# A change to a kernel

A Trainium2 kernel in raw Bass. Each change is traced through the code before it is run; then its result is given, and at the end why.

## The inputs

The reference program's inputs, by name, type and shape:

~~~text
x: float32 [3125, 256]
src: int32 [50000]
dst: int32 [50000]
edge_weight: float32 [50000]
L0_gnn_eps: float32 [1]
L0_gnn_w1: float32 [256, 256]
L0_gnn_b1: float32 [256]
L0_gnn_w2: float32 [256, 256]
L0_gnn_b2: float32 [256]
L1_gnn_W: float32 [4, 256, 64]
L1_gnn_att: float32 [4, 128]
L2_gnn_W1: float32 [256, 256]
L2_gnn_att_src1: float32 [4, 64]
L2_gnn_att_dst1: float32 [4, 64]
L2_gnn_b1: float32 [256]
L2_gnn_W2: float32 [256, 64]
L2_gnn_att_src2: float32 [1, 64]
L2_gnn_att_dst2: float32 [1, 64]
L2_gnn_b2: float32 [64]
L2_gnn_Wf: float32 [64, 256]
L2_gnn_bf: float32 [256]
L3_gnn_wq: float32 [256, 256]
L3_gnn_bq: float32 [256]
L3_gnn_wk: float32 [256, 256]
L3_gnn_bk: float32 [256]
L3_gnn_wv: float32 [256, 256]
L3_gnn_bv: float32 [256]
L3_gnn_ws: float32 [256, 256]
L3_gnn_bs: float32 [256]
L3_gnn_we: float32 [1, 1]
L3_gnn_be: float32 [1]
L3_gnn_g1: float32 [256]
L3_gnn_b1: float32 [256]
L3_gnn_g2: float32 [256]
L3_gnn_b2: float32 [256]
L3_gnn_w_ff1: float32 [256, 512]
L3_gnn_b_ff1: float32 [512]
L3_gnn_w_ff2: float32 [512, 256]
L3_gnn_b_ff2: float32 [256]
~~~

## The kernel

This version passes the check below. Parts that the changes do not touch are left out, as marked.

~~~python
from contextlib import ExitStack
import numpy as np
import concourse.bass as bass
from concourse import mybir
F32 = mybir.dt.float32
I32 = mybir.dt.int32
U8 = mybir.dt.uint8
ALU = mybir.AluOpType
ACT = mybir.ActivationFunctionType
AX = mybir.AxisListType.X
DVE_ENGINE = (mybir.EngineType.DVE,)
PE_ENGINE = (mybir.EngineType.PE,)
P = 128
N, E, D = 3125, 50000, 256
KC = D // P
BLOCKS = -(-N // P)
# ... lines 17 to 19 left out
G = 4
EP = -(-TILES // G)
# ... lines 22 to 24 left out
STEPS = EP * G + BLOCKS - 1
SPARTS = STEPS // G
U = 16
ITERS = STEPS // U
HALF = U // 2
V = 5
VITERS = BLOCKS // V
HEADS, HID = 4, 64
FF = 2 * D
# ... lines 34 to 37 left out
ACCW = D + 2 * HEADS + 1
# ... lines 39 to 41 left out
        self.sem, self.base, total = sem, {}, 0
        for stage, n in totals.items():
            self.base[stage], total = total, total + n
    def at(self, stage, n):
        return self.base[stage] + n
def due(n):
    return not isinstance(n, int) or n > 0
# ... lines 49 to 53 left out
def flow(eng, iters, width, hops, peeled=1):
    blocks = iters * width
    def body(it):
        for v in range(width):
            for lag, work in hops:
                b = width * it + v - lag
                if not isinstance(b, int) or 0 <= b < blocks:
                    work(b, (v - lag) % width, it + (v - lag) // width)
    for it in range(peeled):
# ... lines 63 to 69 stand in the diff
    return isinstance(it, int) and it == 0
def build(nc, x, src, dst, edge_weight, L0_gnn_eps, L0_gnn_w1, L0_gnn_b1, L0_gnn_w2, L0_gnn_b2,
          L1_gnn_W, L1_gnn_att, L2_gnn_W1, L2_gnn_att_src1, L2_gnn_att_dst1, L2_gnn_b1, L2_gnn_W2,
# ... lines 73 to 77 left out
    with ctx:
# ... lines 79 to 88 left out
        ACC = sb("ACC", [P, BLOCKS, ACCW])
        Y = sb("Y", [P, BLOCKS, D])
# ... lines 91 to 94 left out
        nodeA = sb("nodeA", [P, BLOCKS, HEADS])
        nodeB = sb("nodeB", [P, BLOCKS, HEADS])
        nodeC = sb("nodeC", [P, BLOCKS, HEADS])
        rows = sb("rows", [P, U, D + 1])
# ... lines 99 to 104 left out
        LG = sb("LG", [P, STEPS, HEADS])
# ... lines 106 to 110 left out
        LT, FT, BT = (rowbuf[0:SPARTS, i, :].rearrange("p (h j) -> p h j", h=HEADS) for i in range(3))
# ... lines 112 to 122 left out
        inT = flat[:, 0:V * D].rearrange("p (v k n) -> p v k n", v=V, k=KC)
        hidT = flat[:, V * D:V * (D + FF)].rearrange("p (v m n) -> p v m n", v=V, m=FF // P)
        ZW = D + 2 * HEADS
        keys = flat[:, V * (D + FF):V * (2 * D + FF)].rearrange("p (v c) -> p v c", v=V)
        assert V * (2 * D + FF) <= 3 * HEADS * ROW
        midT = {"L0": hidT[:, :, KC:2 * KC, :], "L2b": hidT[:, :, KC:2 * KC, :],
                "L3": keys.rearrange("p v (k n) -> p v k n", k=KC)}
        values = hidT[:, :, 0:KC, :].rearrange("p v m n -> p v (m n)")
# ... lines 131 to 150 left out
        at = [0]
# ... lines 152 to 175 left out
        stat = sb("stat", [P, 3 * V, 6])
        moments = sb("moments", [P, 3 * V, 2])
# ... lines 178 to 192 left out
        w1, w2 = sb("w1", [P, KC, D]), sb("w2", [P, KC, D])
        wz1, wz2 = sb("wz1", [P, KC, ZW]), sb("wz2", [P, KC, ZW])
        wz3 = sb("wz3", [P, KC, HID + 2])
        wf = sb("wf", [HID, D])
        wq, wk = sb("wq", [P, KC, D]), sb("wk", [P, KC, D])
        wv, ws = sb("wv", [P, KC, D]), sb("ws", [P, KC, D])
        wff1, wff2 = sb("wff1", [P, KC, FF]), sb("wff2", [P, FF // P, D])
# ... lines 200 to 202 left out
        bias = {}
# ... lines 204 to 209 left out
        b1c = sb("b1c", [P, KC])
        bff1c = sb("bff1c", [P, FF // P])
        scal = sb("scal", [P, 3])
        PS = [ctx.enter_context(nc.psum_tensor(f"PS{i}", [P, 512], F32)) for i in range(8)]
# ... lines 214 to 235 left out
        WIDTH = {"L0": D, "L1": D, "L2a": D, "L2b": HID, "L3": D + 1}
        EXTRAS = {"L1": HEADS, "L2a": 2 * HEADS + 1, "L2b": 3}
# ... lines 238 to 245 left out
        INPUT, MIDDLE, TERM = 0, V, 2 * V
# ... lines 247 to 254 left out
        def at_block(buf, b):
            return buf[:, bass.ds(b, 1), :].rearrange("p o c -> p (o c)")
        def by_head(table, heads):
            return table[:, 0:BLOCKS * heads].rearrange("p (b h) -> p b h", h=heads)
        def load_blocks(eng, it):
            k = U * it
            _, values = nc.values_load_multi_w_load_instructions(
# ... lines 262 to 264 left out
        def signal(name, totals):
            return Signal(ctx.enter_context(nc.semaphore(name)), totals)
        def each_of(stages, n):
            return {s: n for s in stages}
# ... lines 269 to 274 left out
        DEEP = ["L0", "L2b", "L3"]
        NORMS = {"L0": ("mlp",), "L1": ("gat",), "L2b": ("self",), "L3": ("attended", "fed", "last")}
        NORM_PLACE = {n: V * i for names in NORMS.values() for i, n in enumerate(names)}
# ... lines 278 to 281 left out
        consts_made = signal("consts_made", {"setup": 7})
        setup_v = signal("setup_v", {"setup": 0})
# ... lines 284 to 289 stand in the diff
        onehot_made = signal("onehot_made", each_of(SUMMING, STEPS))
        row_scaled = signal("row_scaled", each_of(SCALED, STEPS))
        extras_put = signal("extras_put", each_of(SCALED, STEPS))
        step_summed = signal("step_summed", each_of(SUMMING, STEPS))
        sum_added = signal("sum_added", each_of(SUMMING, STEPS))
        spread_landed = [signal(f"spread_landed{i}", each_of(SOFTMAX, 16 * ITERS)) for i in range(4)]
        lowhot_made = signal("lowhot_made", each_of(GAT, CHUNKS))
# ... lines 297 to 301 left out
        parts_made = signal("parts_made", each_of(GAT, PARTS_AT))
        query_spread = signal("query_spread", {"L3": STEPS})
        logit_made = signal("logit_made", each_of(GAT, CHUNKS) | {"L3": STEPS})
        edges_stored = signal("edges_stored", {"setup": 16})
        softmax_v = signal("softmax_v", {s: MAXIMA_AT.get(s, SHIFTED_AT[s]) for s in SOFTMAX})
        softmax_p = signal("softmax_p", {s: 5 + len(back_columns(s)) for s in SOFTMAX})
        softmax_a = signal("softmax_a", {s: 2 + len(back_columns(s)) for s in SOFTMAX})
# ... lines 309 to 315 stand in the diff
        branch_made = signal("branch_made", each_of(DEEP, BLOCKS))
        middle_ready = signal("middle_ready", each_of(DEEP, BLOCKS))
        mid_turned = signal("mid_turned", each_of(DEEP, BLOCKS))
        mid_copied = signal("mid_copied", each_of(DEEP, BLOCKS))
        hidden_made = signal("hidden_made", each_of(("L0", "L3"), BLOCKS))
        hidden_acted = signal("hidden_acted", each_of(("L0", "L3"), BLOCKS))
        fed_made = signal("fed_made", {"L3": BLOCKS})
        fed_term_made = signal("fed_term_made", {"L3": BLOCKS})
        last_term_made = signal("last_term_made", {"L3": BLOCKS})
        projected = signal("projected", {"L0": BLOCKS, "L1": BLOCKS, "L2a": BLOCKS, "L2b": 3 * BLOCKS})
        projection_copied = signal("projection_copied", {"L0": BLOCKS, "L1": BLOCKS, "L2a": BLOCKS, "L2b": 3 * BLOCKS})
        norms_of = {}
        for layer, names in NORMS.items():
# ... lines 329 to 331 left out
        kept = signal("kept", each_of(("L0", "L1", "L2b", "L3"), BLOCKS))
# ... lines 333 to 336 left out
        PASSES = [(x, D, None, step_summed, "L0"), (t_z1, D, "L0", row_scaled, "L1"),
# ... lines 338 to 345 left out
        def _(pool):
# ... lines 347 to 352 left out
            def zero_sums(before, stage):
                before()
                nc.gpsimd.memset(ACC[:], 0.0).then_inc(sums_zeroed.sem, 1)
            def power(name):
                sig = norms_of[name]
                def work(b, v, r):
                    i = NORM_PLACE[name] + v
                    pool.wait_ge(sig["variance"].sem, sig["variance"].at(name, b + 1))
                    nc.gpsimd.tensor_tensor(rstd[:, i:i + 1], variance[:, i:i + 1], minus_half[:], ALU.pow)\
                        .then_inc(sig["rstd"].sem, 1)
                return work
            def mlp_term(b, v, r):
                if due(b - V + 1):
                    sig = norms_of["mlp"]["summed"]
                    pool.wait_ge(sig.sem, sig.at("mlp", b - V + 1))
                nc.gpsimd.tensor_tensor(rows[:, TERM + v, 0:D], at_block(X, b), bias["b2"][:], ALU.add)\
                    .then_inc(term_made.sem, 1)
# ... lines 370 to 375 stand in the diff
                nc.gpsimd.tensor_tensor(
                    at_block(ACC, b)[:, 0:D].rearrange("p (h f) -> p h f", h=HEADS),
                    at_block(ACC, b)[:, 0:D].rearrange("p (h f) -> p h f", h=HEADS),
                    at_block(nodeA, b).unsqueeze(2).to_broadcast([P, HEADS, HID]), ALU.mult).then_inc(term_made.sem, 1)
            def scale_loops(b, v, r):
                y = at_block(Y, b).rearrange("p (h f) -> p h f", h=HEADS)
                nc.gpsimd.tensor_tensor(y, y, at_block(nodeB, b).unsqueeze(2).to_broadcast([P, HEADS, HID]),
                                        ALU.mult).then_inc(term_made.sem, 1)
            def self_term(b, v, r):
                nc.gpsimd.tensor_tensor(at_block(X, b), at_block(X, b), bias["bf"][:], ALU.add)\
                    .then_inc(term_made.sem, 1)
            def attended_term(b, v, r):
                nc.gpsimd.tensor_tensor(at_block(Y, b), at_block(X, b), bias["bs"][:], ALU.add)\
# ... lines 389 to 394 stand in the diff
                pool.wait_ge(middle_ready.sem, middle_ready.at("L3", b + 1))
                if due(b - V + 1):
                    sig = norms_of["fed"]["summed"]
                    pool.wait_ge(sig.sem, sig.at("fed", b - V + 1))
                nc.gpsimd.tensor_tensor(rows[:, TERM + v, 0:D], rows[:, MIDDLE + v, 0:D], bias["bff2"][:], ALU.add)\
                    .then_inc(fed_term_made.sem, 1)
            def gather(g):
                table, width, writer, used, stage = PASSES[g]
                if writer:
                    for v in range(V):
                        pool.wait_ge(table_stored[v].sem, table_stored[v].at(writer, TABLE_LOOPS[writer]))
                    if writer in NORMS:
                        pool.wait_ge(kept.sem, kept.at(writer, BLOCKS))
                def body(it):
                    for j in range(U):
                        if j % HALF == 0:
                            if not is_first(it):
                                pool.wait_ge(used.sem, used.at(stage, U * it - U + j + HALF))
                            elif g:
                                _, _, _, before, before_stage = PASSES[g - 1]
                                pool.wait_ge(before.sem, before.at(before_stage, STEPS - U + j + HALF))
                            pool.wait_ge(indices_put.sem, 2 * ITERS * g + j // HALF + 1 + 2 * it)
                            pool.sem_inc(half_opened.sem, 1)
                        pool.indirect_dma_start(
                            out=rows[:, j, 0:width], out_offset=None, in_=table[:, :],
                            in_offset=bass.IndirectOffsetOnAxis(
                                ap=idx[:, j // HALF, j % HALF:j % HALF + 1], axis=0)).then_inc(row_landed[j].sem, 16)
                each(pool, ITERS, body)
            gather(0)
# ... lines 424 to 430 stand in the diff
            flow(pool, VITERS, V, [(0, scale_sums), (1, power("gat"))])
            sig = norms_of["gat"]["summed"]
            zero_sums(lambda: pool.wait_ge(sig.sem, sig.at("gat", BLOCKS)), "L2a")
            gather(2)
            pool.wait_ge(scales_made.sem, scales_made.at("L2a", SCALES["L2a"]))
# ... lines 436 to 447 stand in the diff
            for tile, vec in ((dstI, dst), (srcI, src), (wT, edge_weight)):
                sp.dma_start(tile[0:EFULL, :], vec[0:EFULL * ROW].rearrange("(p j) -> p j", j=ROW))\
# ... lines 450 to 461 left out
            def store(layer, parts, copies):
                def work(b, v, r):
                    sp.wait_ge(projection_copied.sem, projection_copied.at(layer, copies * (b + 1)))
                    for table, rows_of in parts:
                        sp.dma_start(table[bass.ds(b * P, P), :], rows_of(b, v)).then_inc(table_stored[v].sem, 16)
                flow(sp, VITERS, V, [(0, work)])
            def spread_edges(stage):
                def body(it):
                    for s in range(4):
                        c = 4 * it + s
                        if due(c - 3):
# ... lines 473 to 475 left out
                            sp.sem_inc(slot_opened.sem, 1)
# ... lines 477 to 491 left out
                sp.wait_ge(table_stored[v].sem, table_stored[v].at("L2b", TABLE_LOOPS["L2b"]))
            spread_edges("L3")
            def store_out(b, v, r):
                sp.wait_ge(kept.sem, kept.at("L3", b + 1))
                if isinstance(b, int) and b == FULL:
                    sp.dma_start(out[FULL * P:N, :], X[0:REST, FULL, :]).then_inc(out_stored.sem, 16)
                else:
                    sp.dma_start(out[bass.ds(b * P, P), :], at_block(X, b)).then_inc(out_stored.sem, 16)
# ... lines 500 to 502 left out
        def _(dve):
# ... lines 504 to 665 left out
                def body(it):
                    blocks = load_blocks(dve, it)
                    for j in range(U):
                        if j < U - 1:
                            prepare(it, j + 1)
                        elif not is_last(it, ITERS):
                            prepare(it + 1, 0)
                        add(U * it + j, j, blocks[j])
# ... lines 674 to 823 left out
            def scales(stage):
# ... lines 825 to 839 left out
                else:
# ... lines 841 to 860 left out
                    step(vec.tensor_tensor(A, A, C, ALU.mult))
                    step(vec.tensor_tensor(B, B, C, ALU.mult))
                settled()
                assert n[0] == SCALES[stage]
# ... lines 865 to 880 stand in the diff
                    dve.wait_ge(sig["rstd"].sem, sig["rstd"].at(name, b + 1))
                    vec.tensor_scalar(o(b, v), buf(b), moments[:, i, 0:1], rstd[:, i:i + 1], ALU.subtract, ALU.mult)\
                        .then_inc(done.sem, 1)
                return work
# ... lines 885 to 894 stand in the diff
                    dve.wait_ge(sig["centred"].sem, sig["centred"].at(name, b + 1))
                    dve.wait_ge(sig["rstd"].sem, sig["rstd"].at(name, b + 1))
                    vec.scalar_tensor_tensor(o(b, v), buf(b), rstd[:, i:i + 1], term(b), ALU.mult, ALU.add)\
                        .then_inc(done.sem, 1)
                return work
            def x_block(b, v=None):
                return at_block(X, b)
            def acc_block(b, v=None):
                return at_block(ACC, b)[:, 0:D]
            def row_at(place):
                return lambda b, v: rows[:, place + v, 0:D]
            def mlp_input(b, v, r):
                if due(b - V + 1):
                    dve.wait_ge(in_turned.sem, in_turned.at("L0", b - V + 1))
                vec.scalar_tensor_tensor(rows[:, INPUT + v, 0:D], at_block(X, b), onePeps[:], acc_block(b),
                                         ALU.mult, ALU.add).then_inc(input_ready.sem, 1)
            def mlp_sum(b, v, r):
                dve.wait_ge(branch_made.sem, branch_made.at("L0", b + 1))
                dve.wait_ge(term_made.sem, term_made.at("L0", b + 1))
                vec.tensor_tensor(acc_block(b), PS[4 + v % 2][:, 0:D], rows[:, TERM + v, 0:D], ALU.add)\
                    .then_inc(norms_of["mlp"]["summed"].sem, 1)
            def middle_free(layer):
                def work(b, v, r):
                    if due(b - V + 1):
                        dve.wait_ge(mid_turned.sem, mid_turned.at(layer, b - V + 1))
                        if layer == "L3":
                            dve.wait_ge(fed_term_made.sem, fed_term_made.at(layer, b - V + 1))
                        else:
                            dve.wait_ge(kept.sem, kept.at(layer, b - V + 1))
                return work
# ... lines 925 to 932 stand in the diff
            scales("L1")
            def gat_sum(b, v, r):
# ... lines 935 to 992 stand in the diff
            softmax("L3")
            sum_edges("L3")
            scales("L3")
# ... lines 996 to 1005 stand in the diff
                dve.wait_ge(fed_made.sem, fed_made.at("L3", b + 1))
                dve.wait_ge(fed_term_made.sem, fed_term_made.at("L3", b + 1))
                vec.tensor_tensor(acc_block(b), PS[6 + v % 2][:, 0:D], rows[:, TERM + v, 0:D], ALU.add)\
# ... lines 1009 to 1023 stand in the diff
            pe.wait_ge(setup_v.sem, STEP_GE_AT)
            for g in range(G):
                last = mm(PS[0][:, 0:STEPS], ones[0:EP, :], step_ge[:, g, :], start=g == 0, stop=g == G - 1)
            last.then_inc(setup_p.sem, 1)
            pe.wait_ge(setup_v.sem, EDGES_AT)
            for i, t in enumerate((srcT, dstT, wT)):
                for g in range(G):
                    last = mm(PS[1 + i][:, 0:STEPS], t[:, g * P:(g + 1) * P], pick[:, g, :],
                              start=g == 0, stop=g == G - 1)
            last.then_inc(setup_p.sem, 1)
            pe.wait_ge(setup_v.sem, DSTM_AT)
            for g in range(G):
                last = nc.tensor.transpose(PS[4][0:SPARTS, g * P:(g + 1) * P], dstM[:, g::G], ident[:])
            last.then_inc(setup_p.sem, 1)
# ... lines 1038 to 1044 left out
            for i in range(2):
                last = mm(PS[6][0:HEADS, i * SPARTS:(i + 1) * SPARTS], brk[:, i, :], ident[0:SPARTS, 0:SPARTS],
                          start=True, stop=True)
            last.then_inc(setup_p.sem, 1)
            pe.wait_ge(setup_v.sem, PLACES_AT)
            for bank, source in ((1, srcF), (3, dlocF)):
                for g in range(G):
                    last = nc.tensor.transpose(PS[bank][0:SPARTS, g * P:(g + 1) * P], source[:, g::G], ident[:])
            last.then_inc(setup_p.sem, 1)
            pe.wait_ge(setup_v.sem, SETUP_V)
            def sum_edges(stage):
                g = SUM_PASS[stage]
                cols = WIDTH[stage] + EXTRAS.get(stage, 0)
                def body(it):
# ... lines 1059 to 1137 left out
            def turned(layer, place, ready, signal, copied, bank, chunks=KC):
                def work(b, v, r):
                    pe.wait_ge(ready.sem, ready.at(layer, b + 1))
                    if due(b):
                        pe.wait_ge(copied.sem, copied.at(layer, b))
                    for k in range(chunks):
                        last = nc.tensor.transpose(PS[bank][:, k * P:(k + 1) * P],
                                                   rows[:, place + v, k * P:(k + 1) * P], ident[:])
                    last.then_inc(signal.sem, 1)
                return work
            def turned_input(layer, chunks=KC):
                return turned(layer, INPUT, input_ready, in_turned, in_copied, 0, chunks)
            def turned_middle(layer):
                return turned(layer, MIDDLE, middle_ready, mid_turned, mid_copied, 1)
            def product(b, v, bank, left, right, cols, signal):
                for k, (lhsT, rhs) in enumerate(zip(left, right)):
                    last = mm(PS[bank][:, 0:cols], lhsT, rhs, start=k == 0, stop=k == len(left) - 1)
                last.then_inc(signal.sem, 1)
            def projection(layer, source, copied, weights, cols):
                def work(b, v, r):
                    pe.wait_ge(copied.sem, copied.at(layer, b + 1))
                    if due(b - AGE[v] + 1):
                        pe.wait_ge(projection_copied.sem, projection_copied.at(layer, b - AGE[v] + 1))
                    product(b, v, 6 + v % 2, [source[:, v, k, :] for k in range(KC)],
                            [weights[:, k, 0:cols] for k in range(KC)], cols, projected)
                return work
            def hidden(layer, source, copied, weights, mids):
                def work(b, v, r):
                    pe.wait_ge(copied.sem, copied.at(layer, b + 1))
                    if due(b - AGE[v] + 1):
                        pe.wait_ge(hidden_acted.sem, hidden_acted.at(layer, b - AGE[v] + 1))
                    for m in range(mids):
                        for k in range(KC):
                            last = mm(PS[2 + v % 2][:, m * P:(m + 1) * P], weights[:, k, m * P:(m + 1) * P],
                                      source[:, v, k, :], start=k == 0, stop=k == KC - 1)
                    last.then_inc(hidden_made.sem, 1)
                return work
            def from_hidden(layer, weights, mids, bank, added, signal):
                sig = norms_of[added]["summed"]
                def work(b, v, r):
                    pe.wait_ge(hidden_acted.sem, hidden_acted.at(layer, b + 1))
                    if due(b - AGE[v] + 1):
                        pe.wait_ge(sig.sem, sig.at(added, b - AGE[v] + 1))
                    product(b, v, bank + v % 2, [hidT[:, v, m, :] for m in range(mids)],
                            [weights[:, m, :] for m in range(mids)], D, signal)
                return work
            def branch(layer, left, right, bank, banks, added):
                sig = norms_of[added]["summed"]
                def work(b, v, r):
                    age = AGE[v] if banks == 2 else 1
                    pe.wait_ge(in_copied.sem, in_copied.at(layer, b + 1))
                    if due(b - age + 1):
                        pe.wait_ge(sig.sem, sig.at(added, b - age + 1))
                    product(b, v, bank + v % banks, left(v), right, D, branch_made)
                return work
            def queries_keys_values(b, v, r):
                pe.wait_ge(mid_copied.sem, mid_copied.at("L2b", b + 1))
                for i, w in enumerate((wq, wk, wv)):
                    if due(3 * b + i - 4):
                        pe.wait_ge(projection_copied.sem, projection_copied.at("L2b", 3 * b + i - 4))
                    for k in range(KC):
                        last = mm(PS[3 + (3 * v + i) % 5][:, 0:D], midT["L2b"][:, v, k, :], w[:, k, :],
                                  start=k == 0, stop=k == KC - 1)
                    last.then_inc(projected.sem, 1)
            def sums_done(stage):
# ... lines 1203 to 1213 stand in the diff
            sum_edges("L1")
            sums_done("L1")
            flow(pe, VITERS, V, [(0, turned_input("L1")), (1, projection("L1", inT, in_copied, wz2, ZW))])
            pe.wait_ge(projection_copied.sem, projection_copied.at("L1", BLOCKS))
# ... lines 1218 to 1221 left out
            flow(pe, VITERS, V, [(0, turned_input("L2a")), (1, projection("L2a", inT, in_copied, wz3, HID + 2))])
            pe.wait_ge(projection_copied.sem, projection_copied.at("L2a", BLOCKS))
            logits_gat("L2b")
# ... lines 1225 to 1244 stand in the diff
            def put_indices(k, half):
                cols = bass.ds(k, HALF)
                sc.activation(idx[:, half, :], srcK[:, cols], ACT.Copy).then_inc(indices_put.sem, 1)
# ... lines 1248 to 1250 left out
            def edge_loop(g, per_step):
                def body(it):
                    for j in range(U):
                        if per_step:
                            per_step(it, j)
                        if j % HALF == HALF - 1:
                            for i in range(j + 1 - HALF, j + 1):
                                landed(act, g, it, i)
                            put_indices(U * it + U + j + 1 - HALF, j // HALF)
                each(act, ITERS, body)
            def sum_edges(stage):
# ... lines 1262 to 1264 left out
                width, extra = WIDTH[stage], EXTRAS[stage]
# ... lines 1266 to 1273 left out
            def logits_gat(stage):
# ... lines 1275 to 1281 left out
                def body(it):
# ... lines 1283 to 1312 left out
            def copied(layer, o, turned_by, signal, used, bank, chunks=KC, width=P):
                def work(b, v, r):
                    act.wait_ge(turned_by.sem, turned_by.at(layer, b + 1))
                    if due(b - V + 1):
                        used(b - V + 1)
                    sc.activation(o[0:width, v, 0:chunks, :], PS[bank][0:width, 0:chunks * P]
                                  .rearrange("p (k n) -> p k n", k=chunks), ACT.Copy).then_inc(signal.sem, 1)
                return work
            def copied_input(layer, used, chunks=KC, width=P):
                return copied(layer, inT, in_turned, in_copied, used, 0, chunks, width)
            def copied_middle(layer, used):
                return copied(layer, midT[layer], mid_turned, mid_copied, used, 1)
            def activate(layer, mids, func, biases, used):
                def work(b, v, r):
                    act.wait_ge(hidden_made.sem, hidden_made.at(layer, b + 1))
                    if due(b - V + 1):
                        act.wait_ge(used.sem, used.at(layer, b - V + 1))
                    for m in range(mids):
                        last = sc.activation(hidT[:, v, m, :], PS[2 + v % 2][:, m * P:(m + 1) * P], func, bias=biases[:, m:m + 1])
                    last.then_inc(hidden_acted.sem, 1)
                return work
            def copy_out(layer, cols, tabs):
                h = (cols - tabs) // 2
                def work(b, v, r):
                    act.wait_ge(projected.sem, projected.at(layer, b + 1))
                    bank = PS[6 + v % 2]
                    sc.activation(at_block(by_head(tabS, h), b), bank[:, tabs:tabs + h], ACT.Copy)
                    sc.activation(at_block(by_head(tabD, h), b), bank[:, tabs + h:cols], ACT.Copy)
                    sc.activation(at_block(Y, b)[:, 0:tabs], bank[:, 0:tabs], ACT.Copy).then_inc(projection_copied.sem, 1)
                return work
            def scales(stage):
                heads = HEADS_OF[stage]
                act.wait_ge(scales_made.sem, scales_made.at(stage, 7))
                for t in (nodeA, nodeB):
                    sc.activation(t[:, :, 0:heads], t[:, :, 0:heads], ACT.Exp).then_inc(scales_exp.sem, 1)
            def keep_input(b, v, r):
# ... lines 1349 to 1355 stand in the diff
            def stage_input(b, v, r):
                if due(b - V + 1):
                    act.wait_ge(in_turned.sem, in_turned.at("L3", b - V + 1))
                sc.activation(rows[:, INPUT + v, 0:D], at_block(X, b), ACT.Copy).then_inc(input_ready.sem, 1)
            def by(signal, layer, times=1):
                return lambda n: act.wait_ge(signal.sem, signal.at(layer, times * n))
# ... lines 1362 to 1374 stand in the diff
            scales("L2a")
            flow(act, VITERS, V, [(0, clip), (1, copied_input("L2a", by(projected, "L2a"))), (2, copy_out("L2a", HID + 2, HID))])
            logits_gat("L2b")
            softmax("L2b")
# ... lines 1379 to 1392 stand in the diff
          "L3_gnn_wk", "L3_gnn_bk", "L3_gnn_wv", "L3_gnn_bv", "L3_gnn_ws", "L3_gnn_bs", "L3_gnn_we", "L3_gnn_be",
          "L3_gnn_g1", "L3_gnn_b1", "L3_gnn_g2", "L3_gnn_b2", "L3_gnn_w_ff1", "L3_gnn_b_ff1", "L3_gnn_w_ff2",
# ... lines 1395 to 1408 left out
~~~

## The check

Each version is built for the chip and then run in the instruction-level simulator with its race detector on. The run must end, and the outputs must be finite and agree with the reference within bounds. A version can fail by a data race, a semaphore race, a deadlock, NaN or inf, wrong values, a read of memory that it has not written, or a refusal by the build. The simulator fills memory that was never written with NaN and refuses most reads of bytes that still belong to an earlier tile.

## Change 1, to the kernel above

~~~diff
--- before.py
+++ after.py
@@ -63,7 +63,10 @@
         body(it)
     with eng.Fori(peeled, iters) as it:
         body(it)
-    body(iters)
+    most = max(lag for lag, _ in hops)
+    assert most <= width * peeled
+    for it in range(iters, iters + -(-most // width)):
+        body(it)
 def is_last(it, iters):
     return isinstance(it, int) and it == iters - 1
 def is_first(it):
@@ -284,6 +287,8 @@
         setup_p = signal("setup_p", {"setup": 0})
         indices_put = signal("indices_put", {"all": 0})
         slot_opened = signal("slot_opened", {"all": 0})
+        wait_carried = signal("wait_carried", {"all": 0})
+        pool_wait_carried = signal("pool_wait_carried", {"all": 0})
         half_opened = signal("half_opened", {"all": 0})
         row_landed = [signal(f"row_landed{j}", {"all": 0}) for j in range(U)]
         sums_zeroed = signal("sums_zeroed", each_of(SUMMING, 1))
@@ -309,7 +314,9 @@
         scales_made = signal("scales_made", SCALES)
         scales_exp = signal("scales_exp", each_of(("L2a", "L2b"), 2))
         term_made = signal("term_made", each_of(LAYERS, BLOCKS))
-        combined = signal("combined", {"L2a": 3 * BLOCKS, "L2b": 2 * BLOCKS, "L3": BLOCKS})
+        sums_scaled = signal("sums_scaled", each_of(("L2a", "L2b", "L3"), BLOCKS))
+        loop_added = signal("loop_added", each_of(("L2a", "L2b"), BLOCKS))
+        bias_added = signal("bias_added", {"L2a": BLOCKS})
         input_ready = signal("input_ready", each_of(LAYERS, BLOCKS))
         in_turned = signal("in_turned", each_of(LAYERS, BLOCKS))
         in_copied = signal("in_copied", each_of(LAYERS, BLOCKS))
@@ -370,6 +377,7 @@
             def keep(layer):
                 def work(b, v, r):
                     pool.wait_ge(middle_ready.sem, middle_ready.at(layer, b + 1))
+                    pool.sem_inc(pool_wait_carried.sem, 1)
                     nc.gpsimd.tensor_copy(at_block(X, b), rows[:, MIDDLE + v, 0:D]).then_inc(kept.sem, 1)
                 return work
             def scale_sums(b, v, r):
@@ -389,6 +397,7 @@
                     .then_inc(term_made.sem, 1)
             def last_term(b, v, r):
                 pool.wait_ge(input_ready.sem, input_ready.at("L3", b + 1))
+                pool.sem_inc(pool_wait_carried.sem, 1)
                 nc.gpsimd.tensor_tensor(at_block(X, b), at_block(X, b), bias["h2"][:], ALU.add)\
                     .then_inc(last_term_made.sem, 1)
             def fed_term(b, v, r):
@@ -424,7 +433,7 @@
             pool.wait_ge(sum_added.sem, sum_added.at("L0", STEPS))
             pool.wait_ge(features_in.sem, 32)
             pool.wait_ge(weights_in.sem, 16 * len(weight_loads))
-            flow(pool, VITERS, V, [(0, mlp_term), (2, power("mlp")), (2, keep("L0"))], 2)
+            flow(pool, VITERS, V, [(0, mlp_term), (3, power("mlp")), (5, keep("L0"))], 2)
             zero_sums(lambda: pool.wait_ge(input_ready.sem, input_ready.at("L0", BLOCKS)), "L1")
             gather(1)
             pool.wait_ge(scales_made.sem, scales_made.at("L1", SCALES["L1"]))
@@ -436,12 +445,12 @@
             flow(pool, VITERS, V, [(0, scale_loops)])
             zero_sums(lambda: pool.wait_ge(input_ready.sem, input_ready.at("L2a", BLOCKS)), "L2b")
             gather(3)
-            flow(pool, VITERS, V, [(0, self_term), (2, power("self")), (2, keep("L2b"))])
+            flow(pool, VITERS, V, [(0, self_term), (2, power("self")), (4, keep("L2b"))])
             gather(4)
             gather(5)
             pool.wait_ge(sum_added.sem, sum_added.at("L3", STEPS))
-            flow(pool, VITERS, V, [(0, attended_term), (1, last_term), (2, power("attended")), (2, fed_term),
-                                   (4, power("fed")), (4, power("last"))], 2)
+            flow(pool, VITERS, V, [(0, attended_term), (1, power("attended")), (5, power("fed")), (6, power("last")),
+                                   (1, last_term), (2, fed_term)], 2)
         @block.sync
         def _(sp):
             sp.wait_ge(edges_padded.sem, edges_padded.at("setup", 1))
@@ -865,16 +874,27 @@
             def statistics(name, buf):
                 sig = norms_of[name]
                 def work(b, v, r):
+                    dve.wait_ge(sig["summed"].sem, sig["summed"].at(name, b + 1))
+                    dve.sem_inc(wait_carried.sem, 1)
+                    vec.bn_stats(stat[:, NORM_PLACE[name] + v, :], buf(b)).then_inc(sig["stats"].sem, 1)
+                return work
+            def mean_variance(name):
+                sig = norms_of[name]
+                def work(b, v, r):
                     i = NORM_PLACE[name] + v
-                    dve.wait_ge(sig["summed"].sem, sig["summed"].at(name, b + 1))
-                    vec.bn_stats(stat[:, i, :], buf(b)).then_inc(sig["stats"].sem, 1)
                     dve.wait_ge(sig["stats"].sem, sig["stats"].at(name, b + 1))
+                    dve.sem_inc(wait_carried.sem, 1)
                     vec.bn_aggr(moments[:, i, :], stat[:, i, :]).then_inc(sig["moments"].sem, 1)
+                return work
+            def add_eps(name):
+                sig = norms_of[name]
+                def work(b, v, r):
+                    i = NORM_PLACE[name] + v
                     dve.wait_ge(sig["moments"].sem, sig["moments"].at(name, b + 1))
                     vec.tensor_scalar(variance[:, i:i + 1], moments[:, i, 1:2], EPS, None, ALU.add)\
                         .then_inc(sig["variance"].sem, 1)
                 return work
-            def apply(name, buf, o, done, layer):
+            def apply(name, buf, o, done):
                 sig = norms_of[name]
                 def work(b, v, r):
                     i = NORM_PLACE[name] + v
@@ -885,10 +905,11 @@
             def centre(name, buf, gain):
                 sig = norms_of[name]
                 def work(b, v, r):
+                    dve.wait_ge(sig["moments"].sem, sig["moments"].at(name, b + 1))
                     vec.scalar_tensor_tensor(buf(b), buf(b), moments[:, NORM_PLACE[name] + v, 0:1], gain[:],
                                              ALU.subtract, ALU.mult).then_inc(sig["centred"].sem, 1)
                 return work
-            def finish(name, buf, term, o, done, layer):
+            def finish(name, buf, term, o, done):
                 sig = norms_of[name]
                 def work(b, v, r):
                     i = NORM_PLACE[name] + v
@@ -925,8 +946,9 @@
             sum_edges("L0")
             dve.wait_ge(sum_added.sem, sum_added.at("L0", STEPS))
             dve.wait_ge(features_in.sem, 32)
-            flow(dve, VITERS, V, [(0, mlp_input), (2, mlp_sum), (2, statistics("mlp", acc_block)), (2, middle_free("L0")),
-                                  (2, apply("mlp", acc_block, row_at(MIDDLE), middle_ready, "L0"))], 2)
+            flow(dve, VITERS, V, [(3, mlp_sum), (3, statistics("mlp", acc_block)), (4, middle_free("L0")),
+                                  (4, apply("mlp", acc_block, row_at(MIDDLE), middle_ready)),
+                                  (3, mean_variance("mlp")), (0, mlp_input), (3, add_eps("mlp"))], 2)
             logits_gat("L1")
             softmax("L1")
             sum_edges("L1")
@@ -935,58 +957,68 @@
                 dve.wait_ge(term_made.sem, term_made.at("L1", b + 1))
                 vec.tensor_tensor(at_block(X, b), at_block(X, b), acc_block(b), ALU.add)\
                     .then_inc(norms_of["gat"]["summed"].sem, 1)
-            def input_free(layer, extra=None):
-                def work(b, v, r):
-                    if due(b - V + 1):
-                        dve.wait_ge(in_turned.sem, in_turned.at(layer, b - V + 1))
-                        if layer == "L1":
-                            dve.wait_ge(kept.sem, kept.at(layer, b - V + 1))
-                return work
-            flow(dve, VITERS, V, [(0, gat_sum), (0, statistics("gat", x_block)), (1, input_free("L1")),
-                                  (1, apply("gat", x_block, row_at(INPUT), input_ready, "L1"))])
+            def input_free(b, v, r):
+                if due(b - V + 1):
+                    dve.wait_ge(in_turned.sem, in_turned.at("L1", b - V + 1))
+                    dve.wait_ge(kept.sem, kept.at("L1", b - V + 1))
+            flow(dve, VITERS, V, [(0, gat_sum), (0, statistics("gat", x_block)), (1, input_free),
+                                  (1, apply("gat", x_block, row_at(INPUT), input_ready)),
+                                  (0, mean_variance("gat")), (0, add_eps("gat"))])
             logits_gat("L2a")
             softmax("L2a")
             sum_edges("L2a")
             scales("L2a")
-            def self_combine(b, v, r):
-                a = acc_block(b)
-                ah = a.rearrange("p (h f) -> p h f", h=HEADS)
+            def self_scale(b, v, r):
+                ah = acc_block(b).rearrange("p (h f) -> p h f", h=HEADS)
                 vec.tensor_tensor(ah, ah, at_block(nodeA, b).unsqueeze(2).to_broadcast([P, HEADS, HID]), ALU.mult)\
-                    .then_inc(combined.sem, 1)
-                dve.wait_ge(combined.sem, combined.at("L2a", 3 * b + 1))
+                    .then_inc(sums_scaled.sem, 1)
+            def self_add(b, v, r):
+                dve.wait_ge(sums_scaled.sem, sums_scaled.at("L2a", b + 1))
                 dve.wait_ge(term_made.sem, term_made.at("L2a", b + 1))
-                vec.tensor_tensor(a, a, at_block(Y, b), ALU.add).then_inc(combined.sem, 1)
-                dve.wait_ge(combined.sem, combined.at("L2a", 3 * b + 2))
-                vec.tensor_tensor(a, a, bias["b3"][:], ALU.add).then_inc(combined.sem, 1)
-            flow(dve, VITERS, V, [(0, self_combine)])
+                vec.tensor_tensor(acc_block(b), acc_block(b), at_block(Y, b), ALU.add).then_inc(loop_added.sem, 1)
+            def self_bias(b, v, r):
+                dve.wait_ge(loop_added.sem, loop_added.at("L2a", b + 1))
+                vec.tensor_tensor(acc_block(b), acc_block(b), bias["b3"][:], ALU.add).then_inc(bias_added.sem, 1)
+            flow(dve, VITERS, V, [(0, self_scale), (1, self_bias), (0, self_add)])
             logits_gat("L2b")
             softmax("L2b")
             sum_edges("L2b")
             scales("L2b")
-            def self_combine_out(b, v, r):
-                a, y = at_block(ACC, b)[:, 0:HID], at_block(Y, b)[:, 0:HID]
-                vec.tensor_scalar(a, a, at_block(nodeA, b)[:, 0:1], None, ALU.mult).then_inc(combined.sem, 1)
-                dve.wait_ge(combined.sem, combined.at("L2b", 2 * b + 1))
-                vec.scalar_tensor_tensor(a, y, at_block(nodeB, b)[:, 0:1], a, ALU.mult, ALU.add).then_inc(combined.sem, 1)
-                dve.wait_ge(combined.sem, combined.at("L2b", 2 * b + 2))
+            def sums_block(b):
+                return at_block(ACC, b)[:, 0:HID]
+            def out_scale(b, v, r):
+                vec.tensor_scalar(sums_block(b), sums_block(b), at_block(nodeA, b)[:, 0:1], None, ALU.mult)\
+                    .then_inc(sums_scaled.sem, 1)
+            def out_add(b, v, r):
+                dve.wait_ge(sums_scaled.sem, sums_scaled.at("L2b", b + 1))
+                vec.scalar_tensor_tensor(sums_block(b), at_block(Y, b)[:, 0:HID], at_block(nodeB, b)[:, 0:1], sums_block(b),
+                                         ALU.mult, ALU.add).then_inc(loop_added.sem, 1)
+            def out_bias(b, v, r):
+                dve.wait_ge(loop_added.sem, loop_added.at("L2b", b + 1))
                 if due(b - V + 1):
                     dve.wait_ge(in_turned.sem, in_turned.at("L2b", b - V + 1))
-                vec.tensor_tensor(rows[:, INPUT + v, 0:HID], a, bias["b4"][:], ALU.add).then_inc(input_ready.sem, 1)
+                vec.tensor_tensor(rows[:, INPUT + v, 0:HID], sums_block(b), bias["b4"][:], ALU.add)\
+                    .then_inc(input_ready.sem, 1)
             def self_sum(b, v, r):
                 dve.wait_ge(branch_made.sem, branch_made.at("L2b", b + 1))
                 dve.wait_ge(term_made.sem, term_made.at("L2b", b + 1))
                 vec.tensor_tensor(acc_block(b), PS[2][:, 0:D], at_block(X, b), ALU.add)\
                     .then_inc(norms_of["self"]["summed"].sem, 1)
-            def add_biases(b, v, r):
-                for i, (w, o) in enumerate((("bq", at_block(Y, b)), ("bk", keys[:, v, :]), ("bv", values[:, v, :]))):
+            def add_bias(i, w, o):
+                def work(b, v, r):
                     dve.wait_ge(projected.sem, projected.at("L2b", 3 * b + i + 1))
                     if i == 1 and due(b - V + 1):
                         dve.wait_ge(table_stored[v].sem, table_stored[v].at("L2b", 32 * r))
-                    vec.tensor_tensor(o, PS[3 + (3 * v + i) % 5][:, 0:D], bias[w][:], ALU.add)\
+                    vec.tensor_tensor(o(b, v), PS[3 + (3 * v + i) % 5][:, 0:D], bias[w][:], ALU.add)\
                         .then_inc(projection_copied.sem, 1)
-            flow(dve, VITERS, V, [(0, self_combine_out), (3, add_biases), (1, self_sum), (1, statistics("self", acc_block)),
-                                  (1, middle_free("L2b")),
-                                  (1, apply("self", acc_block, row_at(MIDDLE), middle_ready, "L2b"))])
+                return work
+            flow(dve, VITERS, V, [(2, self_sum), (6, add_bias(0, "bq", lambda b, v: at_block(Y, b))),
+                                  (2, statistics("self", acc_block)),
+                                  (6, add_bias(1, "bk", lambda b, v: keys[:, v, :])),
+                                  (0, out_scale), (2, mean_variance("self")),
+                                  (6, add_bias(2, "bv", lambda b, v: values[:, v, :])),
+                                  (2, add_eps("self")), (0, out_add), (3, middle_free("L2b")),
+                                  (3, apply("self", acc_block, row_at(MIDDLE), middle_ready)), (0, out_bias)], 2)
             for v in range(V):
                 dve.wait_ge(table_stored[v].sem, table_stored[v].at("L2b", TABLE_LOOPS["L2b"]))
             logits_dot("L3")
@@ -996,10 +1028,10 @@
             def attended(b, v, r):
                 dve.wait_ge(term_made.sem, term_made.at("L3", b + 1))
                 vec.scalar_tensor_tensor(acc_block(b), acc_block(b), at_block(nodeA, b)[:, 0:1], at_block(Y, b),
-                                         ALU.mult, ALU.add).then_inc(combined.sem, 1)
+                                         ALU.mult, ALU.add).then_inc(sums_scaled.sem, 1)
             def attended_sum(b, v, r):
                 dve.wait_ge(branch_made.sem, branch_made.at("L3", b + 1))
-                dve.wait_ge(combined.sem, combined.at("L3", b + 1))
+                dve.wait_ge(sums_scaled.sem, sums_scaled.at("L3", b + 1))
                 vec.tensor_tensor(acc_block(b), PS[4 + v % 2][:, 0:D], acc_block(b), ALU.add)\
                     .then_inc(norms_of["attended"]["summed"].sem, 1)
             def fed_sum(b, v, r):
@@ -1009,15 +1041,16 @@
                     .then_inc(norms_of["fed"]["summed"].sem, 1)
             def last_term_ready(b, v, r):
                 dve.wait_ge(last_term_made.sem, last_term_made.at("L3", b + 1))
-            flow(dve, VITERS, V, [(0, attended),
-                                  (1, attended_sum), (1, statistics("attended", acc_block)),
-                                  (1, centre("attended", acc_block, bias["g1"])), (1, middle_free("L3")),
-                                  (1, finish("attended", acc_block, lambda b: bias["h1"][:], row_at(MIDDLE), middle_ready, "L3")),
-                                  (3, fed_sum), (3, statistics("fed", acc_block)),
-                                  (3, centre("fed", acc_block, bias["g2"])), (3, last_term_ready),
-                                  (3, finish("fed", acc_block, x_block, acc_block, norms_of["last"]["summed"], "L3")),
-                                  (3, statistics("last", acc_block)),
-                                  (3, apply("last", acc_block, x_block, kept, "L3"))], 2)
+            flow(dve, VITERS, V, [(1, attended_sum), (5, fed_sum), (1, statistics("attended", acc_block)),
+                                  (5, statistics("fed", acc_block)), (6, statistics("last", acc_block)),
+                                  (1, mean_variance("attended")), (5, mean_variance("fed")), (6, mean_variance("last")),
+                                  (1, add_eps("attended")), (5, add_eps("fed")), (6, add_eps("last")),
+                                  (1, centre("attended", acc_block, bias["g1"])), (5, centre("fed", acc_block, bias["g2"])),
+                                  (1, middle_free("L3")),
+                                  (1, finish("attended", acc_block, lambda b: bias["h1"][:], row_at(MIDDLE), middle_ready)),
+                                  (0, attended), (5, last_term_ready),
+                                  (5, finish("fed", acc_block, x_block, acc_block, norms_of["last"]["summed"])),
+                                  (6, apply("last", acc_block, x_block, kept))], 2)
         @block.tensor
         def _(pe):
             mm = nc.tensor.matmul
@@ -1203,11 +1236,10 @@
                 pe.wait_ge(sum_added.sem, sum_added.at(stage, STEPS))
             sum_edges("L0")
             sums_done("L0")
-            flow(pe, VITERS, V, [(0, turned_input("L0")),
-                                 (3, projection("L0", midT["L0"], mid_copied, wz1, ZW)),
-                                 (1, from_hidden("L0", w2, KC, 4, "mlp", branch_made)),
-                                 (0, hidden("L0", inT, in_copied, w1, KC)),
-                                 (2, turned_middle("L0"))], 2)
+            flow(pe, VITERS, V, [(0, turned_input("L0")), (1, hidden("L0", inT, in_copied, w1, KC)),
+                                 (2, from_hidden("L0", w2, KC, 4, "mlp", branch_made)),
+                                 (5, projection("L0", midT["L0"], mid_copied, wz1, ZW)),
+                                 (4, turned_middle("L0"))], 2)
             pe.wait_ge(projection_copied.sem, projection_copied.at("L0", BLOCKS))
             logits_gat("L1")
             softmax("L1")
@@ -1225,20 +1257,19 @@
             softmax("L2b")
             sum_edges("L2b")
             sums_done("L2b")
-            flow(pe, VITERS, V, [(0, turned_input("L2b", 1)), (3, queries_keys_values),
-                                 (0, branch("L2b", lambda v: [inT[0:HID, v, 0, :]], [wf[:]], 2, 1, "self")),
-                                 (1, turned_middle("L2b"))])
+            flow(pe, VITERS, V, [(0, turned_input("L2b", 1)),
+                                 (1, branch("L2b", lambda v: [inT[0:HID, v, 0, :]], [wf[:]], 2, 1, "self")),
+                                 (5, queries_keys_values), (4, turned_middle("L2b"))])
             pe.wait_ge(projection_copied.sem, projection_copied.at("L2b", 3 * BLOCKS))
             logits_dot("L3")
             softmax("L3")
             sum_edges("L3")
             sums_done("L3")
-            flow(pe, VITERS, V, [(0, turned_input("L3")),
-                                 (2, hidden("L3", midT["L3"], mid_copied, wff1, FF // P)),
-                                 (0, branch("L3", lambda v: [inT[:, v, k, :] for k in range(KC)],
+            flow(pe, VITERS, V, [(0, turned_input("L3")), (3, turned_middle("L3")),
+                                 (4, hidden("L3", midT["L3"], mid_copied, wff1, FF // P)),
+                                 (1, branch("L3", lambda v: [inT[:, v, k, :] for k in range(KC)],
                                             [ws[:, k, :] for k in range(KC)], 4, 2, "attended")),
-                                 (1, turned_middle("L3")),
-                                 (2, from_hidden("L3", wff2, FF // P, 6, "fed", fed_made))], 2)
+                                 (5, from_hidden("L3", wff2, FF // P, 6, "fed", fed_made))], 2)
         @block.scalar
         def _(act):
             sc = nc.scalar
@@ -1349,7 +1380,7 @@
                 act.wait_ge(input_ready.sem, input_ready.at("L1", b + 1))
                 sc.activation(at_block(X, b), rows[:, INPUT + v, 0:D], ACT.Copy).then_inc(kept.sem, 1)
             def clip(b, v, r):
-                act.wait_ge(combined.sem, combined.at("L2a", 3 * b + 3))
+                act.wait_ge(bias_added.sem, bias_added.at("L2a", b + 1))
                 if due(b - V + 1):
                     act.wait_ge(in_turned.sem, in_turned.at("L2a", b - V + 1))
                 sc.activation(rows[:, INPUT + v, 0:D], at_block(ACC, b)[:, 0:D], ACT.Relu).then_inc(input_ready.sem, 1)
@@ -1362,13 +1393,13 @@
             edge_loop(0, None)
             act.wait_ge(edges_stored.sem, 16)
             act.wait_ge(weights_in.sem, 16 * len(weight_loads))
-            flow(act, VITERS, V, [(0, copied_input("L0", by(hidden_made, "L0"))), (3, copy_out("L0", ZW, D)),
-                                  (0, activate("L0", KC, ACT.Relu, b1c, branch_made)),
-                                  (2, copied_middle("L0", by(projected, "L0")))], 2)
+            flow(act, VITERS, V, [(0, copied_input("L0", by(hidden_made, "L0"))),
+                                  (1, activate("L0", KC, ACT.Relu, b1c, branch_made)), (5, copy_out("L0", ZW, D)),
+                                  (4, copied_middle("L0", by(projected, "L0")))], 2)
             logits_gat("L1")
             softmax("L1")
             sum_edges("L1")
-            flow(act, VITERS, V, [(0, keep_input), (0, copied_input("L1", by(projected, "L1"))), (1, copy_out("L1", ZW, D))])
+            flow(act, VITERS, V, [(0, copied_input("L1", by(projected, "L1"))), (1, keep_input), (1, copy_out("L1", ZW, D))])
             logits_gat("L2a")
             softmax("L2a")
             sum_edges("L2a")
@@ -1379,14 +1410,14 @@
             sum_edges("L2b")
             scales("L2b")
             flow(act, VITERS, V, [(0, copied_input("L2b", by(branch_made, "L2b"), 1, HID)),
-                                  (1, copied_middle("L2b", by(projected, "L2b", 3)))])
+                                  (4, copied_middle("L2b", by(projected, "L2b", 3)))])
             edge_loop(LOGIT_PASS["L3"], None)
             softmax("L3")
             sum_edges("L3")
             act.wait_ge(sum_added.sem, sum_added.at("L3", STEPS))
             flow(act, VITERS, V, [(0, stage_input), (1, copied_input("L3", by(branch_made, "L3"))),
-                                  (3, activate("L3", FF // P, ACT.Gelu_apprx_tanh, bff1c, fed_made)),
-                                  (2, copied_middle("L3", by(hidden_made, "L3")))], 2)
+                                  (4, copied_middle("L3", by(hidden_made, "L3"))),
+                                  (5, activate("L3", FF // P, ACT.Gelu_apprx_tanh, bff1c, fed_made))], 2)
 INPUTS = ["x", "src", "dst", "edge_weight", "L0_gnn_eps", "L0_gnn_w1", "L0_gnn_b1", "L0_gnn_w2", "L0_gnn_b2",
           "L1_gnn_W", "L1_gnn_att", "L2_gnn_W1", "L2_gnn_att_src1", "L2_gnn_att_dst1", "L2_gnn_b1", "L2_gnn_W2",
           "L2_gnn_att_src2", "L2_gnn_att_dst2", "L2_gnn_b2", "L2_gnn_Wf", "L2_gnn_bf", "L3_gnn_wq", "L3_gnn_bq",
~~~

### Trace

1. The diff, hunk by hunk.
- `flow`: the single `body(iters)` becomes ceil(most/width) tail bodies, plus `assert most <= width * peeled`.
- Signals: `wait_carried` and `pool_wait_carried` are new. `combined` splits into `sums_scaled`, `loop_added`, `bias_added`.
- Pool: `sem_inc` after the wait in `keep` and `last_term`; new lags for L0, L2b and L3 (`rows` MIDDLE/TERM, X, `rstd`).
- DVE: `statistics` splits into `statistics`, `mean_variance`, `add_eps` (`stat`, `moments`, `variance`); `centre` gains a moments wait; `apply` and `finish` lose an argument.
- DVE flows L0, L1, L2a, L2b, L3: split work and new lags (ACC, X, Y, INPUT, MIDDLE, keys, values, PS2 to PS7).
- PE flows L0, L2b, L3: new lags and order, PS0 to PS7.
- ACT: `clip` waits on `bias_added`; new lags in L0, L1, L2b, L3.

2. `flow`. BLOCKS = 25, V = 5, VITERS = 5. With most = 6 and peeled = 2, the peeled ticks are 0 to 9, and lag 6 reaches b = 0 to 3. The loop starts at tick 10 with b = 4 and ends at tick 24 with b = 18. The tail `it` = 5, 6 gives b = 19 to 23, then 24 at v = 0. Every block runs once. With most = 5 and peeled = 1 (PE in L2b), the loop starts at b = 0, and the tail `it` = 5 gives 20 to 24. With most = 0 there is no tail and none is needed. Each printed flow meets the assert: L0 5 ≤ 10, pool L2b 4 ≤ 5, ACT L2b 4 ≤ 5, PE L2b 5 ≤ 5, L3 6 ≤ 10.

3. Does `due` on a loop value produce a bad wait? PE L2b at b = 0 waits for `projection_copied.at("L2b", 3 * b + i - 4)`. The base is 75 (L0, L1 and L2a at 25 each), so the targets are 71 to 73 and already met. ACT `copied_middle` at b = 1 waits for base − 9, also met. L0, whose base is 0, is peeled twice, so lag 5 enters the loop at b = 5 and b − 4 = 1. `table_stored` with `32 * r` at b = 4 has r = 2 + (−6 // 5) = 0, which is met. No target goes below zero.

4. Dependencies inside the DVE norm work. `bn_aggr` waits for `stats` b+1. `add_eps` waits for `moments` b+1. `apply` reads `moments`, and `add_eps` of the same block always comes earlier in DVE order (L0 tick b+3 before b+4; L1 tick b before b+1; L3 "last" in the same tick, eps listed before apply). `centre` waits for `moments` itself. The Trainium skill's Vector page says that the drain does not make a same-engine read-after-write safe and a semaphore does; each such pair has its wait.
Slot reuse: `variance` slot v is rewritten by `add_eps(b+5)`. DVE has already waited for `rstd` b+1 in `apply(b)`, so the pool's read is over. `power(b+5)` rewrites `rstd` only after `variance(b+5)`, incremented on the FIFO DVE after `apply(b)`. This closes.

5. L0 by tick t. PE: turned_input(t), hidden(t−1), from_hidden(t−2), projection(t−5), turned_middle(t−4). ACT: copied_input(t), activate(t−1), copy_out(t−5), copied_middle(t−4). DVE: sum(t−3), stat(t−3), apply(t−4), mean_variance(t−3), mlp_input(t), eps(t−3). Pool: term(t), power(t−3), keep(t−5).
Can `mlp_input(t)`, placed late, lock PE? It stands behind `mlp_sum(t-3)`, which needs from_hidden(t−3) at PE tick t−1, and behind `apply(t-4)`, which needs `power(t-4)` at pool tick t−1 and so eps(t−4) at DVE tick t−1. All are older ticks. PE tick t needs `mlp_input(t)`, ACT tick t−1 and `apply(t-4)` of DVE tick t. ACT tick t follows PE tick t. No cycle.
Slots: MIDDLE waits for `mid_turned` and `kept` of b−5, TERM for `summed` of b−5, inT for `hidden_made` of b−5, midT for `projected` of b−5. `keep(b)` overwrites X(b) after `middle_ready(b)`, which follows `mlp_input(b)` in DVE order. Closed by `pool.wait_ge(middle_ready.sem, middle_ready.at(layer, b + 1))`.

6. L1 and L2a. ACT in L1 now runs copied_input(t) before keep_input(t−1). copied_input(t) needs `apply(t)`, DVE tick t+1, whose `input_free` wants `kept` of block t−5, given at ACT tick t−4. No lock. In L2a, `self_bias(t-1)` waits for `loop_added` t, made by `self_add(t-1)` one tick earlier; `self_add(t)` waits for `sums_scaled` t+1. `clip` waits for `bias_added` b+1 where it used the third `combined` count. The tail runs self_bias(24).

7. L2b. DVE tick t: self_sum(t−2), q(t−6), stat(t−2), k(t−6), scale(t), mean_variance(t−2), v(t−6), eps(t−2), add(t), middle_free(t−3), apply(t−3), out_bias(t). PE: turned_input(t), branch(t−1), qkv(t−5), turned_middle(t−4).
PS2 is one bank: branch(t−1) waits for `summed` of t−2, the first hop of DVE tick t, which needs branch(t−2) at PE tick t−1. Fine.
Banks 3 to 7: item n = 3b+i reuses the bank of n−5 and waits for count n−4. At i = 2 that is item 3b−3, block b−1's query, added at DVE tick b+5. Before it stands only self_sum(b+3), whose branch ran at PE tick b+4. PE is at tick b+5, so no cycle forms. The period of 15 items per five blocks is 0 mod 5, so the banks match across iterations.
Does splitting the bias work still protect values? The `table_stored` wait is only at i = 1, but v of block t−6 comes later in the tick than k. Increment order stays q, k, v per block, matching `3 * b + i + 1`. Y(b) is overwritten by q at tick b+6, after `out_add(b)` read it at tick b.
ACC(b): scale, add and bias are chained by `sums_scaled` and `loop_added`; self_sum(b) overwrites two ticks later, behind its wait for `branch_made`, which PE gives for block b only after it has waited for `input_ready` of block b, given by `out_bias(b)`. INPUT waits for `in_turned`. `apply(t-3)` needs power(t−3) at pool tick t−1; `keep` at pool tick t−2 needs middle_ready(t−6). Older ticks again.

8. L3, where DVE hops 1, 5 and 6 share a tick. Pool: attended_term(t), power att(t−1), fed(t−5), last(t−6), last_term(t−1), fed_term(t−2). DVE emits the three variances before its first `rstd` wait, in the pool's own order. att, fed and last powers depend only on eps earlier in that tick. `last_term(t-1)` needs ACT; `fed_term(t-2)` needs DVE tick t−1.
ACT tick t: copied_input(t−1) and copied_middle(t−4) need PE tick t−1 (turned_middle lag 3), and activate(t−5) needs hidden(t−5) from PE tick t−1. PE tick t then needs ACT tick t and DVE tick t−1 (fed and attended sums of older blocks). DVE tick t needs branch(t−1) and from_hidden(t−5), both PE tick t. The order ACT, PE, DVE with pool alongside is acyclic.
Is ACC(b) safe between the norms? att finish reads it at tick b+1, fed_sum rewrites it at b+5, fed finish writes it at b+5, and last statistics wait for `summed` "last" at b+6. X(b): last_term waits for `input_ready`, after stage_input read it; fed finish waits through `last_term_ready`; apply last writes X at b+6. MIDDLE waits for `mid_turned` and `fed_term_made` of b−5, TERM for fed `summed` of b−5, hidT for `fed_made`.

9. Are the new carriers a race? `wait_carried` is incremented only by DVE, `pool_wait_carried` only by the pool, and no printed line waits on either. They sit between a wait and its instruction, as `half_opened` does. The printed uses of `combined` are all replaced, and every printed call of `apply` and `finish` drops the layer argument. The total semaphore count lies in left-out lines; the growth is four.

10. Stage ends. Pool's L0 flow ends with keep(24), after the last ACC read, so `zero_sums` is safe. Gathers over `rows` that have a writer wait for `table_stored`, and for `kept` if the writer is in `NORMS`. PE's waits after its flows stay.

11. Forecast: the tightest new access is qkv's reuse of banks 3 to 7 against the delayed bias hops, closed by the `projection_copied` wait at 3b+i−4. No fault found; what remains is loop register use and left-out lines.

Verdict before the run: it passes the check (chance of passing: 88 in 100).

### Result

The version passed the check.

## Why change 1 passed

A near version deadlocked:

~~~text
DeadlockException: Deadlock detected!
simulate(): machine quiescent with 14 timeline(s) still parked — deadlock:
  Core 0: DVE waits for PE, PE waits for DVE.
  The program has branches, so an instruction said to be still to come may never run.
  Core 0: DVE is stuck at I-8298 (EventSemaphore, just before kernel.py:1005): branch_made (Sem160) is 25 and must be >= 26. PE I-15224 (Matmult, kernel.py:1187) would add 1, but comes 2 instructions after I-15221, where PE is stuck; 24 more instructions would 
~~~

From that version to this one (the hunks that bear on the fault; 2 others are left out):

~~~diff
--- before.py
+++ after.py
@@ -1013,11 +1013,11 @@
                         .then_inc(projection_copied.sem, 1)
                 return work
-            flow(dve, VITERS, V, [(1, self_sum), (4, add_bias(0, "bq", lambda b, v: at_block(Y, b))),
-                                  (1, statistics("self", acc_block)),
-                                  (4, add_bias(1, "bk", lambda b, v: keys[:, v, :])),
-                                  (0, out_scale), (1, mean_variance("self")),
-                                  (4, add_bias(2, "bv", lambda b, v: values[:, v, :])),
-                                  (1, add_eps("self")), (0, out_add), (0, out_bias), (1, middle_free("L2b")),
-                                  (1, apply("self", acc_block, row_at(MIDDLE), middle_ready))])
+            flow(dve, VITERS, V, [(2, self_sum), (6, add_bias(0, "bq", lambda b, v: at_block(Y, b))),
+                                  (2, statistics("self", acc_block)),
+                                  (6, add_bias(1, "bk", lambda b, v: keys[:, v, :])),
+                                  (0, out_scale), (2, mean_variance("self")),
+                                  (6, add_bias(2, "bv", lambda b, v: values[:, v, :])),
+                                  (2, add_eps("self")), (0, out_add), (3, middle_free("L2b")),
+                                  (3, apply("self", acc_block, row_at(MIDDLE), middle_ready)), (0, out_bias)], 2)
             for v in range(V):
                 dve.wait_ge(table_stored[v].sem, table_stored[v].at("L2b", TABLE_LOOPS["L2b"]))
@@ -1258,7 +1258,7 @@
             sum_edges("L2b")
             sums_done("L2b")
-            flow(pe, VITERS, V, [(0, turned_input("L2b", 1)), (3, turned_middle("L2b")),
+            flow(pe, VITERS, V, [(0, turned_input("L2b", 1)),
                                  (1, branch("L2b", lambda v: [inT[0:HID, v, 0, :]], [wf[:]], 2, 1, "self")),
-                                 (4, queries_keys_values)])
+                                 (5, queries_keys_values), (4, turned_middle("L2b"))])
             pe.wait_ge(projection_copied.sem, projection_copied.at("L2b", 3 * BLOCKS))
             logits_dot("L3")
~~~

The easiest place to break is the DVE flow of L2b against PE's in-order queue. PE runs `(0, turned_input("L2b", 1))` before `(1, branch("L2b", ...` in each tick, so branch(t−1) stands behind the transpose of block t. That transpose waits for `input_ready` of block t, which DVE's `out_bias` gives.

The near version had `(1, self_sum)` as DVE's first hop. At tick 1, self_sum(0) waits for branch(0), before out_bias(1) is issued. PE's turned_input(1), ahead of branch(0), waits for out_bias(1). The message fits: `branch_made` is 25 and must be 26, which is L0's 25 plus block 0. The Matmult that would add 1 comes 2 instructions after the one where PE is stuck. The message is cut before it names PE's wait; `input_ready` of block 1 is likely.

In this version `(2, self_sum)` asks at DVE tick 2 for branch(0), from PE tick 1. That needs only out_bias(1), issued at DVE tick 1. The extra tick breaks the cycle, even with `out_bias` now last.

The deciding rule, that an engine blocked on a wait never issues its later hops, shows in the message. L0 keeps the same margin with `(3, mlp_sum)` against a lag of 2 on PE. L3 may use equal lags, since ACT's `stage_input` gives its `input_ready`.

On a chip. No chip run of this version is shown, and a pass in the simulator leaves that open.

The trace in hindsight. Step 7 decided it: self_sum "needs branch(t−2) at PE tick t−1". It closed with "Fine" and did not name the link the near version broke: that PE tick starts with turned_input(t−1), which needs out_bias(t−1) from DVE tick t−1. Step 11 ranked the reuse of banks 3 to 7 as tightest; its count, item 3b−3 added at DVE tick b+5, recounts correctly. 

The block ranges of step 2, the targets 71 to 73 of step 3 and the ticks of steps 5 and 8 also recount. The pass settles, for the simulator, the doubts about loop registers, the semaphore total and the left-out `AGE`, on which the bank waits of L0 and L3 in steps 5 and 8 rest.

To carry over. When hop lags or order change in a software pipeline across in-order engines, write each engine's hops for a tick t, with their lags, in issue order, and check that a hop waiting on another engine does not stand before the hop which that engine's earlier instruction needs.
